# A change to a kernel

A Trainium2 kernel in raw Bass for eight cores. Each change is traced through the code before it is run; then its result is given, and at the end why.

## The inputs

The reference program's inputs, by name, type and shape, before any split over the cores:

~~~text
x: float32 [2, 512, 512]
ctx_2048: float32 [2, 1024, 512]
pos_BxS2: int32 [2, 1024]
itok_BxS_4096_4607: int32 [2, 512]
L0_xattn_Wq: float32 [2048, 512]
L0_xattn_Wk: float32 [512, 512]
L0_xattn_Wv: float32 [512, 512]
L0_xattn_Wo: float32 [512, 2048]
L0_xattn_q_norm_w: float32 [128]
L0_xattn_k_norm_w: float32 [128]
L0_ffn_gate_w: float32 [8, 512]
L0_ffn_w1: float32 [8, 352, 512]
L0_ffn_w2: float32 [8, 512, 352]
L0_ffn_w3: float32 [8, 352, 512]
L0_ffn_sw1: float32 [352, 512]
L0_ffn_sw2: float32 [512, 352]
L0_ffn_sw3: float32 [352, 512]
L0_ffn_expert_bias: float32 [8]
~~~

## The kernel

This version passes the check below. Parts that the changes do not touch are left out, as marked.

~~~python
from contextlib import ExitStack
import numpy as np
from concourse import mybir
F32, F32R, BF16, I32 = mybir.dt.float32, mybir.dt.float32r, mybir.dt.bfloat16, mybir.dt.int32
ACT, ALU, AX = mybir.ActivationFunctionType, mybir.AluOpType, mybir.AxisListType
CORES = 8
P = 128
B, S, D = 2, 512, 512
CTX = 1024
H, KVH, HD = 16, 4, 128
REP = H // KVH
DC = D // P
XB, CB = S // P, CTX // P
KT = XB + CB
# ... lines 15 to 18 left out
SCALE = 1.0 / float(np.sqrt(np.float32(HD)))
RMS_EPS, LN_EPS = 1e-6, 1e-5
HALF = HD // 2
E, TOP_K, F = 8, 2, 352
NF = -(-F // P)
FP = NF * P
W_EXP = 2 * DC * FP + NF * D
# ... lines 26 to 48 left out
STEPS = KVH * KT
RING = 3
# ... lines 51 to 58 left out
SW_AFTER = {n: -(-(n + 1) * FP // (2 * REP * P)) if n < 2 * DC else 0 for n in range(SW_PIECES)}
# ... lines 60 to 62 left out
HALVES = tuple(slice(j * D // 2, (j + 1) * D // 2) for j in range(2))
LAST_OUT = tuple((h, slice(0, D), h) for h in range(REP - 1)) + ((REP - 1, HALVES[0], 6), (REP - 1, HALVES[1], 3))
def two_pi_parts():
    left, parts = 2 * np.pi, []
    for _ in range(3):
        e = np.floor(np.log2(left)) - 7
        part = np.floor(left / 2.0 ** e) * 2.0 ** e
        parts.append(float(part))
        left -= part
    return parts + [float(np.float32(left))]
# ... lines 73 to 83 left out
def build(nc, x, ctxt, pos, wk, wv, wq, wo, normw, inv_freq, ident, wexp, sw13, sw2, gate, expert_bias, before, out):
    with ExitStack() as top:
        def sem(name):
            return top.enter_context(nc.semaphore(name))
        def sb(name, shape, dt=F32):
            return top.enter_context(nc.sbuf_tensor(name, shape, dt))
        def overlaid(name, shape):
# ... lines 91 to 94 left out
            return plain, sb(name, shape, F32R), short
# ... lines 96 to 98 left out
        vh, vl = kv[:, :, 2 * KEYS:3 * KEYS], kv[:, :, 3 * KEYS:4 * KEYS]
        q_plain, q, _ = overlaid("q", [P, KVH, 2, REP * P])
        xres = sb("xres", [P, D])
        idt = sb("idt", [P, P])
        ones = sb("ones", [P, P])
        minus = sb("minus", [P, P], F32R)
        gatew = sb("gatew", [P, DC, E])
        ebias = sb("ebias", [P, E])
        earlier = sb("earlier", [P, E, E])
        mhalf = sb("mhalf", [P, REP])
        posi = sb("posi", [P, KT], I32)
        posf = sb("posf", [P, KT])
        invf = sb("invf", [P, HALF])
        stats = sb("stats", [P, XB + len(HALVES), 6])
        mv = sb("mv", [P, XB + 1, 2])
        vare = sb("vare", [P, XB + 1])
        rstd = sb("rstd", [P, XB + 1])
        ss = sb("ss", [P, 2, REP])
        sse = sb("sse", [P, 2, REP])
        rr = sb("rr", [P, 2, REP])
        mx = sb("mx", [P, 2, REP, KC + 1])
# ... lines 120 to 125 stand in the diff
        warm = sb("warm", [P, 1])
        WORK = 22912
        work_plain, work, work_16 = overlaid("work", [P, WORK])
        def part(at, n, dt=F32):
            if dt == BF16:
                return work_16[:, 2 * at:2 * (at + n)]
            return (work if dt == F32R else work_plain)[:, at:at + n]
        W = DC * 512
        wkv = part(0, 4 * W, F32R).rearrange("p (k j c d) -> p k j c d", k=2, j=2, c=DC)
        wqs = part(4 * W, 2 * W, F32R).rearrange("p (j c d) -> p j c d", j=2, c=DC)
        at = 6 * W
        st = part(at, 3 * 2 * D, F32R).rearrange("p (s j c k) -> p s j c k", s=3, j=2, c=DC)
        at += 6 * D
        kn = part(at, 2 * 512).rearrange("p (j d) -> p j d", j=2)
        at += 1024
        sq = part(at, REP * HD)
        at += REP * HD
        A_EXPERT_END = at
        kc, ks = [part(at + 1024 * a, 1024).rearrange("p (j d) -> p j d", j=2) for a in range(2)]
        at += 2048
        cos = part(at, KT * HALF).rearrange("p (t d) -> p t d", t=KT)
        at += KT * HALF
        sin = part(at, KT * HALF).rearrange("p (t d) -> p t d", t=KT)
        at += KT * HALF
        tabs = part(at, 3 * 2 * HD).rearrange("p (j a d) -> p j a d", j=3, a=2)
        at += 6 * HD
        nw = part(at, 4 * HD).rearrange("p (k a d) -> p k a d", k=2, a=2)
        at += 4 * HD
        xring = part(at, 2 * D).rearrange("p (j d) -> p j d", j=2)
        at += 2 * D
# ... lines 156 to 160 left out
        at = 0
        p = part(at, RING * 512).rearrange("p (j k) -> p j k", j=RING)
        at += RING * 512
        ph = part(at, RING * 512, F32R).rearrange("p (j k) -> p j k", j=RING)
        at += RING * 512
        pl = part(at, RING * 512, F32R).rearrange("p (j k) -> p j k", j=RING)
        at += RING * 512
        wos = part(at, 2 * REP * D).rearrange("p (j h d) -> p j h d", j=2, h=REP)
        at += 2 * REP * D
        diagm = part(at, 2 * 512, F32R).rearrange("p (j k) -> p j k", j=2)
        xt_split = diagm.rearrange("p j (c k) -> p j c k", c=DC)
        at += 1024
        acc = part(at, 2 * 512).rearrange("p (j k) -> p j k", j=2)
        hs_split = part(at, 2 * FP, F32R).rearrange("p (j k) -> p j k", j=2)
        at += 1024
        oraw = part(at, 512)
        at += 512
        sw2_high = [part(at + f * D, D, F32R) for f in range(2)]
        at += 2 * D
        assert at == 6 * W
        assert at + W_EXP == A_EXPERT_END
        kv_places = kv_16[:, :, :].rearrange("p g k -> p (g k)")
        W_OUT = REP * D
        experts = [part(at + e * W_EXP // 2, W_EXP // 2, BF16) for e in range(2)] + [
            kv_places[:, 4 * W_OUT + e * W_EXP:4 * W_OUT + (e + 1) * W_EXP] for e in range(E - 2)]
        at += W_EXP
        EXPERT_AFTER = [-1, -1] + [(2 * W_OUT + (e + 1) * W_EXP // 2 - 1) // KV_G for e in range(E - 2)]
        sws, sw_low = [part(at, 2 * DC * FP, dt).rearrange("p (k c f) -> p k c f", k=2, c=DC) for dt in (F32, F32R)]
        sw_high = q[:, :, :, :].rearrange("p g j k -> p (g j k)")[:, 0:2 * DC * FP]\
            .rearrange("p (k c f) -> p k c f", k=2, c=DC)
        assert 2 * DC * FP <= (KVH - 1) * 2 * REP * P
        at += 2 * DC * FP
        sw2s, sw2_low = [part(at, NF * D, dt).rearrange("p (f d) -> p f d", f=NF) for dt in (F32, F32R)]
        at += NF * D
        sw2_high.append(part(at, D, F32R))
# ... lines 196 to 202 stand in the diff
        diag_w = part(at, E * P).rearrange("p (e k) -> p e k", e=E)
        at += E * P
        sil = part(at, 2 * FP).rearrange("p (j k) -> p j k", j=2)
        at += 2 * FP
        hs = part(at, FP)
        at += FP
        xe = part(at, D, BF16).rearrange("p (j c k) -> p j c k", j=2, c=DC)
        at += D
        hb = part(at, FP, BF16).rearrange("p (j k) -> p j k", j=2)
        at += FP
        above, tied = [part(at + a * E * E, E * E).rearrange("p (a b) -> p a b", a=E) for a in range(2)]
        at += 2 * E * E
        assert at <= 3 * RING * 512
        banks = top.enter_context(nc.psum_tensor("banks", [P, 8, 512], F32))
        ps_p, ps_t, ps_x = [banks[:, j] for j in (0, 1, 4, 5)], [banks[:, j] for j in (2, 3)], banks[:, 6]
        ps_s, ps_acc, ps_o, ps_gr, ps_m = [banks[:, j] for j in range(RING)], banks[:, 3], banks[:, 4], banks[:, 5], \
            [banks[:, j] for j in (6, 7)]
        ps_sums = [ps_gr] * (KVH - 1) + [ps_acc]
        ps_1, ps_3 = [banks[:, j] for j in (0, 2)], [banks[:, j] for j in (1, 6)]
        ps_y, ps_xt, ps_gate, ps_wb = banks[:, 4], [banks[:, j] for j in (5, 3)], banks[:, 6], \
            [banks[:, j] for j in (7, 3)]
        ps_h, ps_last = banks[:, 5], [banks[:, j] for j in (5, 3)]
        const_loaded, nw_loaded, small_loaded = sem("const_loaded"), sem("nw_loaded"), sem("small_loaded")
        idt_loaded = sem("idt_loaded")
        wk_loaded = [sem(f"wk_loaded{c}") for c in range(DC)]
        wv_loaded = [sem(f"wv_loaded{c}") for c in range(DC)]
        wq_loaded = [sem(f"wq_loaded{j}") for j in range(2)]
        c_loaded = [sem(f"c_loaded{j}") for j in range(2)]
        x_loaded = [sem(f"x_loaded{j}") for j in range(XB)]
        wo_loaded = [sem(f"wo_loaded{j}") for j in range(2)]
        sw_loaded = sem("sw_loaded")
        expert_loaded = [sem(f"expert_loaded{e}") for e in range(E)]
        stored = sem("stored")
        pos_f, ang_step, half_ready, sin_ready, sin_squared, cos_ready = (
            sem("pos_f"), sem("ang_step"), sem("half_ready"), sem("sin_ready"), sem("sin_squared"), sem("cos_ready"))
        made, nw_rot, tabs_done = sem("made"), sem("nw_rot"), sem("tabs_done")
        w_high, w_low, st_high, st_low = sem("w_high"), sem("w_low"), sem("st_high"), sem("st_low")
        wv_low = [sem(f"wv_low{j}") for j in range(2)]
        wq_low = [sem(f"wq_low{j}") for j in range(2)]
        stat_done, mv_done, vare_done, rstd_done = sem("stat_done"), sem("mv_done"), sem("vare_done"), sem("rstd_done")
        xn_done, x_turned = sem("xn_done"), sem("x_turned")
        unit_mm, v_mm = sem("unit_mm"), sem("v_mm")
        kn_copied, squared, rms_eps, rms_done = sem("kn_copied"), sem("squared"), sem("rms_eps"), sem("rms_done")
        direct_done, rot_done = sem("direct_done"), sem("rot_done")
        unit_turned, k_high, k_low, v_high, v_low = (
            sem("unit_turned"), sem("k_high"), sem("k_low"), sem("v_high"), sem("v_low"))
        max_mm, max_done, max_joined, diagm_done = sem("max_mm"), sem("max_done"), sem("max_joined"), sem("diagm_done")
        s_mm, p_done, ph_done, pl_done, pv_mm = sem("s_mm"), sem("p_done"), sem("ph_done"), sem("pl_done"), sem("pv_mm")
        acc_done, sums_mm, inv_done = sem("acc_done"), sem("sums_mm"), sem("inv_done")
        part_sums = sem("part_sums")
        sw_high_done, sw_low_done = sem("sw_high_done"), sem("sw_low_done")
        xt_high_done, xt_low_done = sem("xt_high_done"), sem("xt_low_done")
        hs_turned, hs_high_done, hs_low_done = sem("hs_turned"), sem("hs_high_done"), sem("hs_low_done")
# ... lines 256 to 261 stand in the diff
        def per_head(ap):
            return ap.rearrange("p (h d) -> p h d", d=HD)
        def tile_of(kind, i):
            if kind == "k":
                cols = slice(i * P, (i + 1) * P)
                return kh[:, :, cols], kl[:, :, cols]
            return per_head(q[:, i, 0]), per_head(q[:, i, 1])
        def diagonal(eng, dst, values, n):
            return eng.tensor_tensor(
                dst, idt[:, :].rearrange("p (h k) -> p h k", h=1).broadcast_to([P, n, P]),
                values.rearrange("p (h k) -> p h k", k=1).broadcast_to([P, n, P]), ALU.mult)
        def sw_piece(n):
            if n < 2 * DC:
                return tuple(w[:, n // DC, n % DC] for w in (sws, sw_high, sw_low))
            n -= 2 * DC
            return sw2s[:, n], sw2_high[n], sw2_low[:, n]
        def sums_of(ps):
            return ps.rearrange("p (h k) -> p h k", k=P)[:, :, 0:1].rearrange("p h a -> p (h a)")
        def bank(kind, i):
            return ps_p[PROJ.index((kind, i)) % len(ps_p)]
        def table(kind, i):
            return tabs[:, 2 if kind == "q" else i % 2]
        def tables_made(kind, i):
            return OWN + 2 if kind == "q" else i + 1 + (i > OWN)
        with nc.Block() as block:
            @block.sync
            def _(sp):
# ... lines 289 to 309 left out
                sp.dma_start(xres[:, :], x[:, 0]).then_inc(x_loaded[0], 16)
                sp.dma_start(idt[:, :], ident).then_inc(idt_loaded, 16)
# ... lines 312 to 334 left out
                sp.wait_ge(x_turned, XB)
# ... lines 336 to 340 left out
                for j, cols in enumerate(HALVES):
                    sp.wait_ge(y_added, j + 2)
                    sp.dma_start(out[:, cols], xres[:, cols]).then_inc(stored, 16)
                sp.wait_ge(stored, 16 * len(HALVES))
            @block.tensor
            def _(pe):
                def project(kind, i, first=0, last=DC):
# ... lines 348 to 359 left out
                    ps = bank(kind, i)
                    high, low = st[:, SLOT[tile], 0], st[:, SLOT[tile], 1]
                    for c in range(first, last):
                        pe.matmul(ps, high[:, c], weights[:, 0, c], start=(c == 0), stop=False)
                    for c in range(first, last):
# ... lines 365 to 368 left out
                        pe.matmul(ps, high[:, c], weights[:, 1, c], start=False, stop=False)
                    pe.wait_ge(st_low, tile + 1)
                    for c in range(first, last):
                        mm = pe.matmul(ps, low[:, c], weights[:, 0, c], start=False, stop=(c == DC - 1))
                    if last == DC:
                        mm.then_inc(v_mm if kind == "v" else unit_mm, 1)
                def first_keys():
                    ps, weights = bank("k", 0), wkv[:, 0]
                    high, low = st[:, SLOT[0], 0], st[:, SLOT[0], 1]
                    pe.wait_ge(st_high, 1)
                    for c in range(DC):
                        pe.wait_ge(w_high, c + 1)
                        pe.matmul(ps, high[:, c], weights[:, 0, c], start=(c == 0), stop=False)
                    pe.wait_ge(st_low, 1)
                    for c in range(DC):
                        pe.matmul(ps, low[:, c], weights[:, 0, c], start=False, stop=False)
                        pe.wait_ge(w_low, c + 1)
                        mm = pe.matmul(ps, high[:, c], weights[:, 1, c], start=False, stop=(c == DC - 1))
                    mm.then_inc(unit_mm, 1)
                def turn(kind, i):
# ... lines 389 to 395 left out
                    for h in range(REP):
                        cols = slice(h * P, (h + 1) * P)
                        pe.matmul(ps_t[u % 2][:, cols], kc[:, u % 2, cols], idt[:, :], start=True, stop=False,
                                  is_transpose=True)
                        mm = pe.matmul(ps_t[u % 2][:, cols], ks[:, u % 2, cols], idt[:, :], start=False, stop=True,
                                       is_transpose=True)
                    mm.then_inc(unit_turned, 1)
                def turn_x(m):
                    if m == 0:
                        pe.wait_ge(idt_loaded, 16)
                    pe.wait_ge(xn_done, m + 1)
                    if m:
                        pe.wait_ge(st_low, X_TILES[m - 1] + 1)
                    for c in range(DC):
                        cols = slice(c * P, (c + 1) * P)
                        mm = pe.transpose(ps_x[:, cols], xring[:, m % 2, cols], idt[:, :])
                    mm.then_inc(x_turned, 1)
                def maxima(g, k):
# ... lines 414 to 421 left out
                    for h in range(*heads):
                        at = (h - heads[0]) * n
                        mm = pe.matmul(ps_m[max_bank(j)][:, at:at + n], q[:, g, 0, h * P:(h + 1) * P],
                                       kh[:, g, first * P:last * P], start=True, stop=True)
                    mm.then_inc(max_mm, 1)
# ... lines 427 to 446 left out
                def values(s):
# ... lines 448 to 460 left out
                    pe.matmul(ps_o, vh[:, g, keys], pl[:, s % RING], start=False, stop=(kt == KT - 1)).then_inc(pv_mm, 1)
                def sums(g):
# ... lines 463 to 465 left out
                    for h in range(REP):
                        cols = slice(h * P, (h + 1) * P)
                        mm = pe.matmul(ps_sums[g][:, cols], acc[:, g % 2, cols], ones[:, :], start=True, stop=True)
                    mm.then_inc(sums_mm, 1)
                def last_sums():
                    pe.wait_ge(p_done, STEPS)
                    for h in range(REP):
                        cols = slice(h * P, (h + 1) * P)
                        mm = pe.matmul(ps_m[1][:, cols], p[:, (STEPS - 1) % RING, cols], ones[:, :],
                                       start=True, stop=True)
                    mm.then_inc(sums_mm, 1)
# ... lines 477 to 484 left out
                def project_out_last():
                    g = KVH - 1
                    pe.wait_ge(wo_loaded[g % 2], 16 * (g // 2 + 1))
                    for h, cols, ps in LAST_OUT:
# ... lines 489 to 491 left out
                        pe.matmul(banks[:, ps, 0:cols.stop - cols.start], oraw[:, h * P:(h + 1) * P],
                                  wos[:, g % 2, h, cols], start=True, stop=True).then_inc(out_mm, 1)
                def idle(ps, count):
                    for _ in range(count):
                        pe.matmul(ps, minus[:, :], minus[:, :].rearrange("p (a k) -> p a k", a=1)
# ... lines 497 to 504 left out
                    (project, "v", 5), (project, "k", 6), (turn, "k", 2), (project, "k", 7), (turn, "k", 3),
                    (turn, "q", 0), (project, "v", 6), (project, "q", 1), (project, "k", 8), (turn, "k", 4),
                    (turn, "k", 5), (maxima, 0, 0), (project, "v", 7), (maxima, 0, 1), (project, "q", 2),
                    (turn, "k", 6), (turn_x, 2), (maxima, 0, 2), (project, "v", 8), (maxima, 0, 3), (turn, "k", 7),
                    (project, "k", 9), (maxima, 0, 4), (turn_x, 3), (turn, "q", 1), (turn, "k", 8),
                    (project, "q", 3), (maxima, 0, 5), (project, "k", 10), (turn, "q", 2), (project, "k", 11),
                    (turn, "k", 9), (maxima, 0, 6), (project, "v", 9), (turn, "q", 3), (maxima, 0, 7),
                    (project, "v", 10), (turn, "k", 10), (maxima, 0, 8), (maxima, 0, 9), (turn, "k", 11),
                    (project, "v", 11, 0, 2), (maxima, 0, 10), (project, "v", 11, 2, 4), (maxima, 0, 11),
                ):
                    step(*what)
                for s in range(RING):
                    scores(s)
                for s in range(RING):
                    shift(s)
                for k in MAXIMA[0]:
                    maxima(1, k)
                for s in range(STEPS):
                    g, kt = divmod(s, KT)
                    if RING <= s + 2 < STEPS:
                        scores(s + 2)
                        shift(s + 2)
# ... lines 527 to 534 stand in the diff
                    if g:
                        if kt == 1:
# ... lines 537 to 542 stand in the diff
                for j in range(len(HALVES)):
# ... lines 544 to 550 stand in the diff
                for c in range(DC):
                    pe.wait_ge(xt_copied, c * len(HALVES) // DC + 1)
                    mm = pe.matmul(ps_gate[:, 0:E], xt[:, c], gatew[:, c], start=(c == 0), stop=(c == DC - 1))
                mm.then_inc(gated, 1)
                def up(r, weights, moving):
                    if r >= 2:
                        pe.wait_ge(h_done, r - 1)
                    for k in range(2):
                        ps = (ps_1, ps_3)[k][r % 2]
                        for f in range(NF):
                            cols = slice(f * P, (f + 1) * P)
                            for c in range(DC):
                                mm = pe.matmul(ps[:, cols], weights[:, k, c, cols], moving[:, c],
                                               start=(c == 0), stop=(c == DC - 1))
# ... lines 565 to 580 stand in the diff
                    mm.then_inc(hs_turned, 1)
                def shared_down():
                    pe.wait_ge(hs_low_done, 1)
                    for f in range(NF):
                        cols = slice(f * P, (f + 1) * P)
                        pe.matmul(ps_y, hs_split[:, 0, cols], sw2_high[f], start=False, stop=False)
                        pe.matmul(ps_y, hs_split[:, 0, cols], sw2_low[:, f], start=False, stop=False)
                        mm = pe.matmul(ps_y, hs_split[:, 1, cols], sw2_high[f], start=False, stop=(f == NF - 1))
                    mm.then_inc(down_mm, 1)
                def down(r, hidden, weights):
                    pe.wait_ge(h_done, r + 1)
                    last = r == E
                    for cols, ps in zip(HALVES, ps_last) if last else ((slice(0, D), ps_y),):
                        for f in range(NF):
                            mm = pe.matmul(ps[:, 0:cols.stop - cols.start], hidden[:, f * P:(f + 1) * P],
                                           weights[:, f, cols], start=(f == 0 and (r == 1 or last)),
                                           stop=(f == NF - 1 and last))
                        mm.then_inc(down_mm, 1)
                def expert_up(e):
                    pe.wait_ge(expert_loaded[e], 16)
                    pe.wait_ge(xe_done, e + 1)
                    up(1 + e, experts[e][:, 0:2 * DC * FP].rearrange("p (k c f) -> p k c f", k=2, c=DC), xe[:, e % 2])
                def expert_down(e):
                    down(1 + e, hb[:, e % 2],
                         experts[e][:, 2 * DC * FP:W_EXP].rearrange("p (f d) -> p f d", f=NF))
# ... lines 606 to 612 left out
                for e in range(E):
# ... lines 614 to 619 left out
                expert_down(E - 1)
            @block.scalar
            def _(act):
# ... lines 623 to 649 left out
                def sines(k):
                    tiles = ANGLE_PARTS[k]
                    act.wait_ge(ang_step, ANGLE_STEPS * (k + 1))
                    act.activation(turns[:, tiles], ang[:, tiles], ACT.Sin, scale=0.5).then_inc(half_ready, 1)
                    act.activation(sin[:, tiles], ang[:, tiles], ACT.Sin).then_inc(sin_ready, 1)
                def squares(kind, i):
# ... lines 656 to 661 left out
                    for h in range(REP):
                        cols = slice(h * HD, (h + 1) * HD)
                        act.activation(sq[:, cols], bank(kind, i)[:, cols], ACT.Square, scale=float(HD) ** -0.5,
                                       accum_out=ss[:, u % 2, h:h + 1]).then_inc(squared, 1)
                def normed(kind, i):
# ... lines 667 to 671 left out
                    for h in range(REP):
                        cols = slice(h * HD, (h + 1) * HD)
                        act.activation(kn[:, u % 2, cols], bank(kind, i)[:, cols], ACT.Copy,
                                       scale=rr[:, u % 2, h:h + 1]).then_inc(kn_copied, 1)
# ... lines 676 to 721 left out
                for s in range(STEPS):
# ... lines 723 to 727 left out
                    act.activation(p[:, s % RING], ps_s[s % RING], ACT.Exp, scale=SCALE).then_inc(p_done, 1)
                    if s >= RING:
                        act.wait_ge(pv_mm, s - RING + 1)
                    act.activation(ph[:, s % RING], ps_s[s % RING], ACT.Exp, scale=SCALE).then_inc(ph_done, 1)
                    if (g, kt) in SW_AT:
                        n = SW_AT[g, kt]
                        if SW_AFTER[n]:
                            act.wait_ge(s_mm, KT * SW_AFTER[n])
                        act.wait_ge(sw_loaded, 32)
                        copy(sw_piece(n)[1], sw_piece(n)[0]).then_inc(sw_high_done, 1)
                    if (g and kt == 0) or s == STEPS - 1:
                        done = g if kt == 0 else KVH
                        act.wait_ge(pv_mm, KT * done)
                        if done > 1:
                            act.wait_ge(out_mm, REP * (done - 1))
                        for cols in (slice(0, D),) if s < STEPS - 1 else [slice(h * P, (h + 1) * P) for h in range(REP)]:
                            copy(oraw[:, cols], ps_o[:, cols]).then_inc(o_copied, 1)
                act.activation(warm[:, :], ones[:, 0:1], ACT.Sigmoid)
                for j in range(len(HALVES)):
                    act.wait_ge(xt_turned, j + 1)
                    copy(xt[:, j * DC // 2:(j + 1) * DC // 2], ps_xt[j][:, 0:D // 2].rearrange("p (c k) -> p c k", k=P))\
                        .then_inc(xt_copied, 1)
                for j in range(len(HALVES)):
# ... lines 751 to 763 stand in the diff
            @block.gpsimd
            def _(pool):
                def rsqrt(m):
                    pool.wait_ge(mv_done, m + 1)
                    pool.tensor_scalar(vare[:, m:m + 1], mv[:, m, 1:2], LN_EPS, None, ALU.add).then_inc(vare_done, 1)
                    pool.wait_ge(vare_done, m + 1)
                    pool.tensor_tensor(rstd[:, m:m + 1], vare[:, m:m + 1], mhalf[:, 0:1], ALU.pow).then_inc(rstd_done, 1)
                def tables(i, j, k):
                    for a, src in ((0, cos), (1, sin)):
                        last = pool.tensor_tensor(
                            tabs[:, j, a].rearrange("p (a d) -> p a d", a=2),
                            src[:, i:i + 1, :].broadcast_to([P, 2, HALF]),
                            nw[:, k, a].rearrange("p (a d) -> p a d", a=2), ALU.mult)
                    last.then_inc(tabs_done, 1)
                def key_tables(i):
                    if i >= 2:
                        pool.wait_ge(rot_done, UNIT["k", i - 2] + 1)
                        pool.wait_ge(direct_done, UNIT["k", i - 2] + 1)
                    for k, tiles in enumerate(ANGLE_PARTS):
                        if i == tiles.start:
                            pool.wait_ge(sin_ready, k + 1)
# ... lines 785 to 796 left out
                def direct(kind, i):
# ... lines 798 to 802 left out
                    pool.tensor_tensor(per_head(kc[:, u % 2]), per_head(kn[:, u % 2]),
                                       table(kind, i)[:, 0:1, :].broadcast_to([P, REP, HD]), ALU.mult)\
                        .then_inc(direct_done, 1)
                def value_weights_low(c):
                    pool.wait_ge(w_high, DC + c + 1)
                    pool.tensor_tensor(wkv[:, 1, 1, c], wraw[1][:, c], wkv[:, 1, 0, c].bitcast(F32), ALU.subtract)\
                        .then_inc(wv_low[1], 1)
                def query_weights_low(g, c):
                    pool.wait_ge(w_high, DC * (2 + g) + c + 1)
                    pool.tensor_tensor(wqs[:, 1, c], wraw[g % 2][:, c], wqs[:, 0, c].bitcast(F32), ALU.subtract)\
# ... lines 813 to 818 left out
                pool.tensor_scalar(minus[:, :], ones[:, :], -1.0, None, ALU.mult).then_inc(made, 1)
                pool.wait_ge(nw_loaded, 16)
                pool.tensor_scalar(nw[:, :, 1, 0:HALF], nw[:, :, 0, HALF:HD], -1.0, None, ALU.mult).then_inc(nw_rot, 1)
# ... lines 822 to 833 left out
                    (rms, "q", 2), (query_weights_low, 3, 1), (key_tables, 9), (direct, "k", 8),
                    (query_weights_low, 3, 3), (key_tables, 10), (rms, "k", 9), (direct, "q", 2), (direct, "k", 9),
                    (rms, "q", 3), (key_tables, 11), (rms, "k", 10), (direct, "q", 3), (direct, "k", 10),
                    (rms, "k", 11), (direct, "k", 11),
                ):
                    step(*what)
                pool.wait_ge(v_mm, KT)
                pool.wait_ge(rot_done, NU)
                pool.wait_ge(direct_done, NU)
                pool.wait_ge(squared, REP * NU)
                for e in range(E):
                    if EXPERT_AFTER[e] < 0:
                        load_expert(e)
                for s in range(STEPS):
                    g, kt = divmod(s, KT)
                    pool.wait_ge(ph_done, s + 1)
                    if s >= RING:
                        pool.wait_ge(pv_mm, s - RING + 1)
                    pool.tensor_tensor(pl[:, s % RING], p[:, s % RING], ph[:, s % RING].bitcast(F32), ALU.subtract)\
                        .then_inc(pl_done, 1)
                    if g and kt == 1:
                        pool.wait_ge(pv_mm, KT * g)
                        for e in range(E):
# ... lines 857 to 862 stand in the diff
                    tiles = ANGLE_PARTS[k]
                    shape = [P, tiles.stop - tiles.start, HALF]
                    a, whole = ang[:, tiles], turns[:, tiles]
                    round_up = 1.5 * 2.0 ** 23
                    if k == 0 and first == 0:
                        dve.wait_ge(const_loaded, 32)
                        dve.tensor_copy(posf[:, :], posi[:, :]).then_inc(pos_f, 1)
                        dve.wait_ge(pos_f, 1)
                    for step in range(first, last):
                        if step or k:
                            dve.wait_ge(ang_step, ANGLE_STEPS * k + step)
                        if step == 0:
                            done = dve.tensor_tensor(
                                a, posf[:, tiles].rearrange("p (t a) -> p t a", a=1).broadcast_to(shape),
                                invf[:, :].rearrange("p (a d) -> p a d", a=1).broadcast_to(shape), ALU.mult)
                        elif step == 1:
                            done = dve.tensor_scalar(whole, a, 1 / (2 * np.pi), round_up, ALU.mult, ALU.add)
                        elif step == 2:
                            done = dve.tensor_scalar(whole, whole, round_up, None, ALU.subtract)
                        elif step < ANGLE_STEPS - 1:
                            done = dve.scalar_tensor_tensor(out=a, in0=whole, scalar=-two_pi_parts()[step - 3], in1=a,
                                                            op0=ALU.mult, op1=ALU.add)
                        else:
                            limit = float(np.float32(3.1415925))
                            done = dve.tensor_scalar(a, a, limit, -limit, ALU.min, ALU.max)
                        done.then_inc(ang_step, 1)
                def cosines(k):
                    tiles = ANGLE_PARTS[k]
                    dve.wait_ge(half_ready, k + 1)
                    dve.tensor_tensor(cos[:, tiles], turns[:, tiles], turns[:, tiles], ALU.mult).then_inc(sin_squared, 1)
                    dve.wait_ge(sin_squared, k + 1)
                    dve.tensor_scalar(cos[:, tiles], cos[:, tiles], -2.0, 1.0, ALU.mult, ALU.add).then_inc(cos_ready, 1)
                def low(i):
# ... lines 896 to 900 left out
                    dve.tensor_tensor(st[:, SLOT[i], 1], src, st[:, SLOT[i], 0].bitcast(F32), ALU.subtract)\
                        .then_inc(st_low, 1)
                def key_weights_low(c):
                    dve.wait_ge(w_high, c + 1)
                    dve.tensor_tensor(wkv[:, 0, 1, c], wraw[0][:, c], wkv[:, 0, 0, c].bitcast(F32), ALU.subtract)\
                        .then_inc(w_low, 1)
                def value_weights_low(c):
                    dve.wait_ge(w_high, DC + c + 1)
                    dve.tensor_tensor(wkv[:, 1, 1, c], wraw[1][:, c], wkv[:, 1, 0, c].bitcast(F32), ALU.subtract)\
                        .then_inc(wv_low[0], 1)
                def query_weights_low(g, c):
                    dve.wait_ge(w_high, DC * (2 + g) + c + 1)
                    dve.tensor_tensor(wqs[:, 1, c], wraw[g % 2][:, c], wqs[:, 0, c].bitcast(F32), ALU.subtract)\
                        .then_inc(wq_low[0], 1)
                def statistics(m):
                    src = xring[:, m % 2] if m else xres[:, :]
# ... lines 917 to 919 left out
                    dve.bn_aggr(mv[:, m, :], stats[:, m, :]).then_inc(mv_done, 1)
                def normalise_x(m):
                    src = xring[:, m % 2] if m else xres[:, :]
                    dst = xring[:, m % 2]
                    dve.wait_ge(rstd_done, m + 1)
                    dve.wait_ge(mv_done, m + 1)
                    dve.tensor_scalar(dst, src, mv[:, m, 0:1], rstd[:, m:m + 1], ALU.subtract, ALU.mult)\
                        .then_inc(xn_done, 1)
                def rotate(kind, i):
# ... lines 929 to 934 left out
                    dve.tensor_tensor(per_head(ks[:, u % 2]).rearrange("p h (a d) -> p h a d", a=2), halves[:, :, ::-1, :],
                                      table(kind, i)[:, 1:2].rearrange("p h (a d) -> p h a d", a=2)
                                      .broadcast_to([P, REP, 2, HALF]), ALU.mult).then_inc(rot_done, 1)
                def value_low(i):
# ... lines 939 to 943 left out
                    dve.tensor_tensor(vl[:, :, cols], per_head(bank("v", i)), vh[:, :, cols].bitcast(F32), ALU.subtract)\
                        .then_inc(v_low, 1)
                def turned_low(kind, i):
# ... lines 947 to 949 left out
                    dve.tensor_tensor(lower, per_head(ps_t[u % 2]), upper.bitcast(F32), ALU.subtract).then_inc(k_low, 1)
# ... lines 951 to 1000 left out
                def add_head(g, h):
# ... lines 1002 to 1005 left out
                    dve.scalar_tensor_tensor(out=xres[:, :], in0=ps_gr, scalar=inv[:, g % 2, h:h + 1], in1=xres[:, :],
                                             op0=ALU.mult, op1=ALU.add).then_inc(x_added, 1)
                for s in range(STEPS):
                    g, kt = divmod(s, KT)
                    if 1 <= kt and s < STEPS - 1:
# ... lines 1011 to 1015 left out
                        last = kt == KT - 1 or s == STEPS - 2
# ... lines 1017 to 1027 left out
                    if (g, kt) in SW_AT:
# ... lines 1029 to 1031 left out
                        dve.tensor_tensor(low, plain, high.bitcast(F32), ALU.subtract).then_inc(sw_low_done, 1)
                    if s == STEPS - 1:
                        dve.wait_ge(sums_mm, KVH)
                        dve.tensor_copy(inv[:, g % 2], sums_of(ps_sums[g])).then_inc(part_sums, 1)
                        add_head(g - 1, REP - 1)
                        dve.wait_ge(part_sums, 1)
                        dve.wait_ge(sums_mm, KVH + 1)
                        dve.tensor_tensor(inv[:, g % 2], inv[:, g % 2], sums_of(ps_m[1]), ALU.add).then_inc(part_sums, 1)
                        dve.wait_ge(part_sums, 2)
                        dve.reciprocal(inv[:, g % 2], inv[:, g % 2]).then_inc(inv_done, 1)
                    if g and kt == 2:
                        dve.wait_ge(sums_mm, g)
                        dve.reciprocal(inv[:, (g - 1) % 2], sums_of(ps_gr)).then_inc(inv_done, 1)
                dve.wait_ge(inv_done, KVH)
                for n, (h, cols, ps) in enumerate(LAST_OUT):
                    dve.wait_ge(out_mm, REP * (KVH - 1) + n + 1)
                    dve.wait_ge(x_added, REP * (KVH - 1) + min(n, REP - 1))
                    dve.scalar_tensor_tensor(out=xres[:, cols], in0=banks[:, ps, 0:cols.stop - cols.start],
                                             scalar=inv[:, (KVH - 1) % 2, h:h + 1], in1=xres[:, cols], op0=ALU.mult, op1=ALU.add)\
                        .then_inc(x_added, 1)
                for j, cols in enumerate(HALVES):
                    dve.wait_ge(x_added, REP * KVH + j)
                    dve.bn_stats(stats[:, XB + j, :], xres[:, cols]).then_inc(stat_done, 1)
                dve.wait_ge(stat_done, XB + len(HALVES))
# ... lines 1056 to 1065 stand in the diff
                    dve.tensor_tensor(xt_split[:, 1, chunks], xt[:, chunks], xt_split[:, 0, chunks].bitcast(F32),
                                      ALU.subtract).then_inc(xt_low_done, 1)
                def rows(ap):
                    return ap.rearrange("p (a e) -> p a e", a=1).broadcast_to([P, E, E])
                def cols(ap):
                    return ap.rearrange("p (e a) -> p e a", a=1).broadcast_to([P, E, E])
                dve.wait_ge(scored, 1)
                dve.tensor_tensor(pick[:, :], score[:, :], ebias[:, :], ALU.add).then_inc(picking, 1)
                dve.wait_ge(picking, 1)
                dve.tensor_tensor(tied[:, :, :], rows(pick[:, :]), cols(pick[:, :]), ALU.is_equal).then_inc(picking, 1)
                dve.tensor_tensor(above[:, :, :], rows(pick[:, :]), cols(pick[:, :]), ALU.is_gt).then_inc(picking, 1)
                dve.wait_ge(picking, 2)
                dve.tensor_tensor(tied[:, :, :], tied[:, :, :], earlier[:, :, :], ALU.mult).then_inc(picking, 1)
                dve.wait_ge(picking, 4)
                dve.tensor_tensor(above[:, :, :], above[:, :, :], tied[:, :, :], ALU.add).then_inc(picking, 1)
# ... lines 1081 to 1087 stand in the diff
                    diagonal(dve, diag_w[:, j * 4:j * 4 + 4], weight[:, j * 4:j * 4 + 4], 4).then_inc(diagw_done, 1)
                def expert_input(e):
                    dve.wait_ge(wb_mm, e // 4 + 1)
                    if e >= 2:
                        dve.wait_ge(up_mm, e)
                    dve.tensor_tensor(xe[:, e % 2], xt, ps_wb[e // 4][:, (e % 4) * P:(e % 4 + 1) * P]
                                      .rearrange("p (a k) -> p a k", a=1).broadcast_to([P, DC, P]), ALU.mult)\
                        .then_inc(xe_done, 1)
                def hidden(r, dst):
                    dve.wait_ge(silu_done, r + 1)
                    if r >= 3:
                        dve.wait_ge(down_mm, r - 2)
# ... lines 1100 to 1106 stand in the diff
                    hidden(1 + e, hb[:, e % 2])
                    if e == 2:
                        dve.wait_ge(hs_high_done, 1)
                        dve.tensor_tensor(hs_split[:, 1], ps_h[:, 0:FP], hs_split[:, 0].bitcast(F32), ALU.subtract)\
                            .then_inc(hs_low_done, 1)
                dve.wait_ge(down_mm, E)
                dve.tensor_tensor(xres[:, :], xres[:, :], ps_y, ALU.add).then_inc(y_added, 1)
                dve.wait_ge(y_added, 1)
                for j, cols in enumerate(HALVES):
                    dve.wait_ge(down_mm, E + j + 1)
                    dve.tensor_tensor(xres[:, cols], xres[:, cols], ps_last[j][:, 0:D // 2], ALU.add).then_inc(y_added, 1)
def kernel(**inputs):
    import concourse.bacc as bacc
    from concourse.bass_utils import run_bass_kernel_spmd
    i = {k: np.asarray(v) for k, v in inputs.items()}
    def across(row):
        return np.broadcast_to(row, (P,) + row.shape)
    def chunked(w):
        return w.reshape(-1, DC, P).transpose(2, 1, 0)
    def up_weight(w):
        rows = np.zeros(w.shape[:-2] + (FP, D), w.dtype)
        rows[..., :F, :] = w
        return np.moveaxis(rows.reshape(w.shape[:-2] + (FP, DC, P)), (-1, -2, -3), (-3, -2, -1))
    def down_weight(w):
        rows = np.zeros(w.shape[:-2] + (FP, D), w.dtype)
        rows[..., :F, :] = np.swapaxes(w, -1, -2)
        return np.swapaxes(rows.reshape(w.shape[:-2] + (NF, P, D)), -2, -3)
    laid = {
        "wk": chunked(i["L0_xattn_Wk"]),
        "wv": chunked(i["L0_xattn_Wv"]),
        "wq": np.stack([chunked(w) for w in i["L0_xattn_Wq"].reshape(KVH, REP * HD, D)]),
        "wo": i["L0_xattn_Wo"].reshape(D, KVH, REP, HD).transpose(1, 3, 2, 0),
# ... lines 1139 to 1141 left out
        "wexp": np.concatenate([up_weight(i["L0_ffn_w1"]).reshape(E, P, -1), up_weight(i["L0_ffn_w3"]).reshape(E, P, -1),
                                down_weight(i["L0_ffn_w2"]).reshape(E, P, -1)], axis=2),
# ... lines 1144 to 1147 left out
        "before": across(np.tril(np.ones((E, E), np.float32), -1)),
# ... lines 1149 to 1151 left out
    for core in range(CORES):
        b, t = divmod(core, XB)
        order = [t] + [n for n in range(XB) if n != t]
        tiles = i["x"][b].reshape(XB, P, D)[order]
        pos = np.empty((KT, P), np.int32)
        pos[list(C_TILES)] = i["pos_BxS2"][b].reshape(CB, P)
        pos[list(X_TILES)] = i["itok_BxS_4096_4607"][b].reshape(XB, P)[order]
# ... lines 1159 to 1168 left out
    args.append(nc.dram_tensor("out_0", (P, D), F32, kind="ExternalOutput").ap())
# ... lines 1170 to 1172 left out
    return np.concatenate([r["out_0"] for r in results]).reshape(B, S, D)
~~~

## The check

Each version is built for the chip and then run in the instruction-level simulator with its race detector on. The run must end, and the outputs must be finite and agree with the reference within bounds. A version can fail by a data race, a semaphore race, a deadlock, NaN or inf, wrong values, a read of memory that it has not written, or a refusal by the build. The simulator fills memory that was never written with NaN and refuses most reads of bytes that still belong to an earlier tile. The race detector takes semaphore waits and drains, with what follows from them, as order. Queue order serves between TensorE's matmuls and transposes, except in the row-tile case below; on another engine it does not order a compute instruction's write after an earlier compute instruction's read, whatever the distance. It also counts as data races, when nothing orders them, two engines on one PSUM bank and 32-partition quadrant, reads included; two matmuls from different row tiles of one tiling mode into one bank and quadrant; and two Pool instructions in which different Q7 cores both read or both write the same 16 partitions, the cores being counted from each operand's start partition. A wait on an engine's compute instruction covers its earlier compute instructions. Most reads of SBUF or PSUM bytes last written under another tensor's name are refused, padding included.

## Change 1, to the kernel above

~~~diff
--- before.py
+++ after.py
@@ -120,6 +120,7 @@
         mtop = sb("mtop", [P, 2, REP])
         inv = sb("inv", [P, 2, REP])
         score = sb("score", [P, E])
+        scaled = sb("scaled", [P, E])
         pick = sb("pick", [P, E])
         rank = sb("rank", [P, E])
         weight = sb("weight", [P, E])
@@ -196,7 +197,7 @@
         at += D
         assert at <= WORK
         at = 0
-        xn2 = part(at, D)
+        xc = part(at, D)
         at += D
         xt = part(at, D).rearrange("p (c k) -> p c k", c=DC)
         at += D
@@ -256,6 +257,7 @@
         o_copied, out_mm = sem("o_copied"), sem("out_mm")
         x_added, xt_turned, xt_copied, gated, scored = (
             sem("x_added"), sem("xt_turned"), sem("xt_copied"), sem("gated"), sem("scored"))
+        scores_scaled, hs_padded = sem("scores_scaled"), sem("hs_padded")
         picking, weighed, diagw_done, wb_mm = sem("picking"), sem("weighed"), sem("diagw_done"), sem("wb_mm")
         xe_done, up_mm, silu_done, h_done, down_mm, y_added = (
             sem("xe_done"), sem("up_mm"), sem("silu_done"), sem("h_done"), sem("down_mm"), sem("y_added"))
@@ -527,8 +529,6 @@
                     if g + 1 < KVH and s:
                         for k in MAXIMA[kt]:
                             maxima(g + 1, k)
-                    if s == STEPS - 1:
-                        last_sums()
                     values(s)
                     if s == STEPS - 3:
                         sums(g)
@@ -537,6 +537,7 @@
                             sums(g - 1)
                         elif OUT_AT <= kt < OUT_AT + REP - (g == KVH - 1):
                             project_out(g - 1, kt - OUT_AT)
+                last_sums()
                 project_out(KVH - 2, REP - 1)
                 project_out_last()
                 idle(ps_o, KEEP_WARM)
@@ -544,7 +545,7 @@
                     pe.wait_ge(xn_done, XB + j + 1)
                     for c in range(j * DC // 2, (j + 1) * DC // 2):
                         at = c * P - HALVES[j].start
-                        mm = pe.transpose(ps_xt[j][:, at:at + P], xn2[:, c * P:(c + 1) * P], idt[:, :])
+                        mm = pe.transpose(ps_xt[j][:, at:at + P], xc[:, c * P:(c + 1) * P], idt[:, :])
                     mm.then_inc(xt_turned, 1)
                 idle(ps_o, KEEP_WARM_COPY)
                 pe.wait_ge(small_loaded, 48)
@@ -565,16 +566,17 @@
                     mm.then_inc(up_mm, 1)
                 def shared_up(k, chunks):
                     pe.wait_ge(sw_low_done, SW_PIECES)
-                    ps = (ps_1, ps_3)[k][0][:, 0:FP]
+                    ps = (ps_1, ps_3)[k][0][:, 0:F]
                     for c in chunks:
                         pe.wait_ge(xt_low_done, c * len(HALVES) // DC + 1)
-                        pe.matmul(ps, xt_split[:, 0, c], sw_high[:, k, c], start=(c == 0), stop=False)
-                        pe.matmul(ps, xt_split[:, 0, c], sw_low[:, k, c], start=False, stop=False)
-                        mm = pe.matmul(ps, xt_split[:, 1, c], sw_high[:, k, c], start=False, stop=(c == DC - 1))
+                        pe.matmul(ps, xt_split[:, 0, c], sw_high[:, k, c, 0:F], start=(c == 0), stop=False)
+                        pe.matmul(ps, xt_split[:, 0, c], sw_low[:, k, c, 0:F], start=False, stop=False)
+                        mm = pe.matmul(ps, xt_split[:, 1, c], sw_high[:, k, c, 0:F], start=False, stop=(c == DC - 1))
                     if (k, c) == (1, DC - 1):
                         mm.then_inc(up_mm, 1)
                 def turn_hidden():
                     pe.wait_ge(h_done, 1)
+                    pe.wait_ge(hs_padded, 1)
                     for f in range(NF):
                         cols = slice(f * P, (f + 1) * P)
                         mm = pe.transpose(ps_h[:, cols], hs[:, cols], idt[:, :])
@@ -751,13 +753,18 @@
                     copy(xt_split[:, 0, j * DC // 2:(j + 1) * DC // 2],
                          ps_xt[j][:, 0:D // 2].rearrange("p (c k) -> p c k", k=P)).then_inc(xt_high_done, 1)
                 act.wait_ge(gated, 1)
-                act.activation(score[:, :], ps_gate[:, 0:E], ACT.Sigmoid).then_inc(scored, 1)
+                act.wait_ge(rstd_done, XB + 1)
+                act.activation(score[:, :], ps_gate[:, 0:E], ACT.Sigmoid, scale=rstd[:, XB:XB + 1]).then_inc(scored, 1)
                 act.activation(warm[:, :], ones[:, 0:1], ACT.Silu)
                 for r in range(1 + E):
                     act.wait_ge(up_mm, r + 1)
                     if r >= 2:
                         act.wait_ge(h_done, r - 1)
-                    act.activation(sil[:, r % 2], ps_1[r % 2][:, 0:FP], ACT.Silu).then_inc(silu_done, 1)
+                    if r == 0:
+                        act.activation(sil[:, 0, 0:F], ps_1[0][:, 0:F], ACT.Silu, scale=rstd[:, XB:XB + 1])\
+                            .then_inc(silu_done, 1)
+                    else:
+                        act.activation(sil[:, r % 2], ps_1[r % 2][:, 0:FP], ACT.Silu).then_inc(silu_done, 1)
                     if r == 3:
                         act.wait_ge(hs_turned, 1)
                         copy(hs_split[:, 0], ps_h[:, 0:FP]).then_inc(hs_high_done, 1)
@@ -857,6 +864,11 @@
                             if EXPERT_AFTER[e] == g - 1:
                                 load_expert(e)
                 rsqrt(XB)
+                pool.wait_ge(scored, 1)
+                pool.wait_ge(rstd_done, XB + 1)
+                pool.tensor_scalar(scaled[:, :], score[:, :], rstd[:, XB:XB + 1], None, ALU.mult).then_inc(scores_scaled, 1)
+                pool.wait_ge(pv_mm, STEPS)
+                pool.memset(hs[:, F:FP], 0.0).then_inc(hs_padded, 1)
             @block.vector
             def _(dve):
                 def angles(k, first, last):
@@ -1056,10 +1068,8 @@
                 dve.bn_aggr(mv[:, XB, :], stats[:, XB:XB + len(HALVES), :].rearrange("p a k -> p (a k)"))\
                     .then_inc(mv_done, 1)
                 for cols in HALVES:
-                    dve.wait_ge(rstd_done, XB + 1)
                     dve.wait_ge(mv_done, XB + 1)
-                    dve.tensor_scalar(xn2[:, cols], xres[:, cols], mv[:, XB, 0:1], rstd[:, XB:XB + 1],
-                                      ALU.subtract, ALU.mult).then_inc(xn_done, 1)
+                    dve.tensor_scalar(xc[:, cols], xres[:, cols], mv[:, XB, 0:1], None, ALU.subtract).then_inc(xn_done, 1)
                 for j in range(len(HALVES)):
                     chunks = slice(j * DC // 2, (j + 1) * DC // 2)
                     dve.wait_ge(xt_high_done, j + 1)
@@ -1081,7 +1091,8 @@
                 dve.wait_ge(picking, 5)
                 dve.tensor_reduce(rank[:, :], above[:, :, :], AX.X, ALU.add).then_inc(picking, 1)
                 dve.wait_ge(picking, 6)
-                dve.scalar_tensor_tensor(out=weight[:, :], in0=rank[:, :], scalar=float(TOP_K), in1=score[:, :],
+                dve.wait_ge(scores_scaled, 1)
+                dve.scalar_tensor_tensor(out=weight[:, :], in0=rank[:, :], scalar=float(TOP_K), in1=scaled[:, :],
                                          op0=ALU.is_lt, op1=ALU.mult).then_inc(weighed, 1)
                 dve.wait_ge(weighed, 1)
                 for j in range(2):
@@ -1100,7 +1111,10 @@
                     dve.tensor_tensor(dst, sil[:, r % 2], ps_3[r % 2][:, 0:FP], ALU.mult).then_inc(h_done, 1)
                 expert_input(0)
                 expert_input(1)
-                hidden(0, hs)
+                dve.wait_ge(silu_done, 1)
+                dve.wait_ge(rstd_done, XB + 1)
+                dve.scalar_tensor_tensor(out=hs[:, 0:F], in0=ps_3[0][:, 0:F], scalar=rstd[:, XB:XB + 1], in1=sil[:, 0, 0:F],
+                                         op0=ALU.mult, op1=ALU.mult).then_inc(h_done, 1)
                 for e in range(E):
                     if 0 < e < E - 1:
                         expert_input(e + 1)
~~~

### Trace

1. Hunks in diff order.
 - `scaled`: a new [P, 8] fp32 SBUF tensor.
 - `xn2` becomes `xc`, work columns 0–511.
 - Two semaphores: `scores_scaled`, `hs_padded`.
 - `last_sums()` moves from before `values(47)` to after the step loop; it reads `p` slot 2, writes bank 7 and increments `sums_mm`.
 - The transposes read `xc`.
 - `shared_up` uses 352 columns in place of 384 in banks 0 and 1.
 - `turn_hidden` gains a wait on `hs_padded`.
 - Scalar: sigmoid and the r = 0 Silu take `scale=rstd`, with a wait before the sigmoid.
 - Pool: makes `scaled`, then zeroes `hs[:, F:FP]`.
 - Vector: the centring loses its `rstd_done` wait and the rstd factor; `weight` reads `scaled`; `hidden(0, hs)` is replaced by an inline operation.

2. Algebra. Does rstd reach every use of the normalised row exactly once?
 - The gate product is `pe.matmul(ps_gate[:, 0:E], xt[:, c], gatew[:, c], ...)`. Its output partitions are tokens, so the [P,1] scale on the sigmoid is the token's own rstd.
 - The shared branch computes Silu(rstd·a) and (b·rstd)·sil, again with tokens on partitions.
 - For the experts, `xe` is xt times the broadcast weight. The weight is now mask·score·rstd, so xe = xc·rstd·score, as before.
 - `pick` still uses the unscaled `score`, so ranking is untouched. The values agree up to rounding.

3. Places. Columns: xc 0–511, xt 512–1023, diag_w 1024–2047, sil 2048–2815, hs 2816–3199. `p` covers 0–1535, `ph` 1536–3071 and `pl` 3072–4607. The pad `hs[:, 352:384]` is columns 3168–3199, inside `pl` slot 0.

4. Does the pad memset land on live `pl` data? STEPS = 4·12 = 48. Slot 0 is used at s = 0, 3, …, 45. Pool writes it at s = 45, and `values(45)` reads it in the matmul that carries `.then_inc(pv_mm, 1)`. Pool runs `pool.wait_ge(pv_mm, STEPS)`, that is 48, before the memset, so every such read has completed. Pool's own write at s = 45 has to precede that read; the `pl_done` wait in `values` is among left-out lines, but the passing kernel's reader needs it and the change does not touch it. All operands start at partition 0, so the Q7 core split is the same. The pad goes through `work_plain`, the same name that the inline Vector write and the transpose read use, so the name rule holds.

5. Are all 384 columns of `hs` written before the transposes? Vector writes 0–351 with `h_done` 1 and Pool writes 352–383 with `hs_padded` 1. `turn_hidden` waits for both. For f = 2 it reads 256–383, which mixes the two writers and is covered. The zeros make hidden rows 352–383 zero, so `ps_h[:, 0:FP]` is finite throughout.

6. Does anything read columns 352–383 of banks 0 and 1, or of `sil[:, 0]`, after the narrower `shared_up`? At r = 0 both Silu and the inline product use 0:F. The next use of that parity is r = 2, where `up` writes all 384 columns with start on c = 0. Slot 1 was always full width. The `sw_high`/`sw_low` slices lie inside their tiles, and 352 columns fit one bank.

7. Removed wait: `dve.wait_ge(rstd_done, XB + 1)` before the centring. It ordered Vector after Pool's step loop, and xc overwrites `p` slot 0, which Pool reads at s = 45. Is that still ordered? Vector has passed `dve.wait_ge(out_mm, REP * (KVH - 1) + n + 1)`, up to 17. Those matmuls are issued after `values(47)`, whose `pl` operand Pool made after reading `p`. TensorE completes matmuls in program order by the Trainium skill's tensor-engine page, and a completed `pl` product implies Pool's subtract. The same chain covers TensorE's reads of `p`. Scalar's writes to slot 0 precede Pool's reads. Vector's own reads of `p` for `acc` precede `sums`, which `sums_mm` 4 covers. The removed wait is redundant here.

8. The kept `mv_done` wait covers the read of `mv` and, being later than `bn_stats`, the earlier xres writes. Pool reads `mv` concurrently, a read against a read.

9. New readers of `rstd[:, XB]`. Scalar waits `rstd_done` 5 before the sigmoid, and its r = 0 Silu follows on that queue. Pool waits on its own `rstd_done` before `scaled`; the skill's GPSIMD page warns that consecutive Pool instructions are no barrier, and this wait meets that. Vector waits before the inline operation. Nobody rewrites the column later.

10. `last_sums` moved. `sums_mm`: sums(0), sums(1), sums(2) give 3, sums(3) at s = 45 gives 4, `last_sums` gives 5. Vector waits 4, copies, runs `add_head(2, 3)`, then waits 5. `last_sums` waits only `p_done` 48, which Scalar issues without needing Vector's final work. The matmul `add_head(2, 3)` needs is `project_out(KVH - 2, REP - 1)`, directly behind `last_sums`, so no cycle appears. Does `p` slot 2 survive the later read? Columns 1024–1535 are next written by `diag_w`, after gate matmuls that come later on TensorE. Bank 7 is next written by the weight broadcast, after Vector's reads.

11. Pool's new chain: `rsqrt`, wait `scored`, `scaled`, wait `pv_mm`, memset. `scored` needs `gated`, `xt_copied` and `xn_done`; none needs `hs_padded` or `scores_scaled`. Vector's `weighed` needs `scores_scaled`, and the memset needs only `pv_mm`, already reached. The order of `turn_hidden` among left-out lines cannot close a cycle, since nothing Pool waits for lies behind it.

12. Inline operation versus `hidden(0, hs)`: the removed helper's printed wait at r = 0 is `silu_done` 1, which is kept. That implies `up_mm` 1, so bank 1 is complete, and Scalar reads bank 0, a different bank. It increments `h_done` once as before, so the r = 2 reuse of banks and `sil[:, 0]` keeps its counts.

13. Legality: `scalar_tensor_tensor` has one PSUM tensor input, one SBUF tensor and a pointer scalar, all from partition 0. Scalar's pointer scale is allowed, and Pool touches only SBUF. `scaled` costs 32 bytes per partition.

14. Weighing: no fault stands. The riskiest access is the centring's write over `p` slot 0 without `rstd_done`, closed by the `out_mm` waits; next is the pad over `pl`, closed by `pool.wait_ge(pv_mm, STEPS)`. The forecast is that the version runs to the end and matches the reference.

Verdict before the run: it passes the check (chance of passing: 88 in 100).

### Result

The version passed the check. It also gave the right result on a Trainium2 chip.

## Why change 1 passed

A near version failed with a data race:

~~~text
RaceCondition: Single-core race (core 0)
WRITE(work_plain) without proper synchronization with prior op READ(work) which is PE instruction #894, but this WRITE is only synchronized with PE instructions through #891.
Prior Instruction I-1563 :  PE Matmult wait:S[pl_done]>=46 out=[dt.float32@banks_set+2048:[[4096, 128], [1, 512]]] in=[dt.float32r@work_set+3072:[[22912, 128], [1, 512]], dt.float32r@kv_set+22656:[[24576, 128], [1, 128]]] start_tensor_calc=False stop_tensor_calc=False tile_size=(128, 128) tile_position=(0, 0)  update:S[pv_mm]++1
Current Instruction I-3087 :  PL Memset out=[dt.float32@work_plain_set+3168:[[22912, 128], [1, 32]]] mode=Const constant=0  update:S[hs_padded]++1
~~~

From that version to this one:

~~~diff
--- before.py
+++ after.py
@@ -864,9 +864,10 @@
                             if EXPERT_AFTER[e] == g - 1:
                                 load_expert(e)
-                pool.memset(hs[:, F:FP], 0.0).then_inc(hs_padded, 1)
                 rsqrt(XB)
                 pool.wait_ge(scored, 1)
                 pool.wait_ge(rstd_done, XB + 1)
                 pool.tensor_scalar(scaled[:, :], score[:, :], rstd[:, XB:XB + 1], None, ALU.mult).then_inc(scores_scaled, 1)
+                pool.wait_ge(pv_mm, STEPS)
+                pool.memset(hs[:, F:FP], 0.0).then_inc(hs_padded, 1)
             @block.vector
             def _(dve):
~~~

The place most easily broken is the new Pool `memset` of `hs[:, F:FP]`. `hs` starts at column 2816 of the work buffer, so the pad is columns 3168 to 3199, inside `pl` slot 0 (3072 to 3583). That slot's last user is s = 45, read by the matmul of `values(45)`.

The near version issues the memset straight after the step loop. Pool's last wait there, at s = 47, is `pool.wait_ge(pv_mm, s - RING + 1)`, which is 45 and covers only `values(44)`. The message names exactly this: the PE read at `work_set+3072` waiting `pl_done>=46` is #894, while the memset at `work_plain_set+3168` is ordered only through #891.

This version puts `pool.wait_ge(pv_mm, STEPS)`, 48, directly before the memset, which covers s = 45. The move alone also puts the memset behind `rsqrt(XB)`, whose `mv_done` follows Vector's `out_mm` waits; that version was not run. `turn_hidden` waits for `hs_padded`, so the transposes read written zeros.

The rule, from the check and the message: a write must be ordered, by semaphore waits or drains and what follows from them, after another engine's earlier read of the same bytes.

The trace in hindsight. Step 4 decided it: it found s = 45 as the last use of `pl` slot 0 and closed it with `pv_mm` 48, the ordering the near version lacked. Step 14 ranked the centring over `p` slot 0 first and the pad second; the near run broke at the pad.

Step 7's claim that Vector's `acc` reads precede `sums` rests on left-out waits, as does step 4's `pl_done` ordering. Step 11 sets aside the left-out place of `turn_hidden`. The pass settles these for the check, and the chip gave the right result.

To carry over. When a fill is added to a buffer laid over a ring slot, find the last step that used that slot and check that the writer's semaphore wait reaches that step, since the loop's own reuse wait stops RING steps short of the last step.
